# A change to a kernel

A Trainium2 kernel in raw Bass. Each change is traced through the code before it is run; then its result is given, and at the end why.

## The inputs

From the reference program:

~~~python
kernel_name = 'mk_conv_seq_d4_conv_nhwc128_d1afa3'
~~~

The reference program's inputs, by name, type and shape:

~~~text
x: float32 [4, 64, 64, 128]
L0_conv_qkv_w: float32 [128, 384]
L0_conv_qkv_b: float32 [384]
L0_conv_proj_w: float32 [128, 128]
L0_conv_proj_b: float32 [128]
L0_conv_rpb: float32 [4, 13, 13]
L0_conv_g1_w: float32 [128, 64]
L0_conv_g1_b: float32 [64]
L0_conv_g2_w: float32 [64, 1]
L0_conv_g2_b: float32 [1]
L1_conv_gn_scale: float32 [128]
L1_conv_gn_bias: float32 [128]
L1_conv_wq: float32 [128, 128]
L1_conv_bq: float32 [128]
L1_conv_wk: float32 [128, 128]
L1_conv_bk: float32 [128]
L1_conv_wv: float32 [128, 128]
L1_conv_bv: float32 [128]
L1_conv_wo: float32 [128, 128]
L1_conv_bo: float32 [128]
L2_conv_W_left: float32 [128, 128]
L2_conv_b_left: float32 [128]
L2_conv_W_right: float32 [128, 128]
L2_conv_b_right: float32 [128]
L2_conv_W_gate: float32 [128, 128]
L2_conv_b_gate: float32 [128]
L2_conv_W_eq: float32 [128, 128]
L2_conv_b_eq: float32 [128]
L2_conv_W_out: float32 [128, 128]
L2_conv_b_out: float32 [128]
L2_conv_ln_scale: float32 [128]
L2_conv_ln_bias: float32 [128]
L3_conv_Win: float32 [128, 512]
L3_conv_conv_w: float32 [256, 1, 3, 3]
L3_conv_conv_b: float32 [256]
L3_conv_Wxproj: float32 [256, 10]
L3_conv_dt_weight: float32 [4, 256, 8]
L3_conv_A_log: float32 [1024, 1]
L3_conv_D_param: float32 [1024]
L3_conv_dt_bias: float32 [1024]
L3_conv_gamma: float32 [256]
L3_conv_beta: float32 [256]
L3_conv_Wout: float32 [256, 128]
~~~

## The kernel

This version passes the check below. Parts that the changes do not touch are left out, as marked.

~~~python
from contextlib import ExitStack
import numpy as np
import concourse.bass as bass
from concourse import mybir
F32 = mybir.dt.float32
F32R = mybir.dt.float32r
ALU = mybir.AluOpType
ACT = mybir.ActivationFunctionType
AX = mybir.AxisListType
NI = 4
HW = 64
TOK = HW * HW
C = 128
def f32(t):
    return t.bitcast(F32)
class Stage:
    def __init__(self, nc, ctx, name):
        self.nc, self.ctx, self.name, self.sems = nc, ctx, name, []
    def sb(self, name, shape, dt=F32):
        return self.ctx.enter_context(self.nc.sbuf_tensor(f"{self.name}_{name}", shape, dt))
    def ps(self, name, shape, dt=F32):
        return self.ctx.enter_context(self.nc.psum_tensor(f"{self.name}_{name}", shape, dt))
    def sem(self, name):
        s = self.nc.alloc_semaphore(f"{self.name}_{name}")
        self.sems.append(s)
        return s
    def slots(self, name, n):
        return [self.sem(f"{name}{i}") for i in range(n)]
    def run(self, sync, tensor, scalar, vector, gpsimd):
# ... lines 30 to 35 left out
        self.nc.clear_and_free_semaphores(self.sems)
        self.nc.all_engine_barrier()
class Waits:
    def __init__(self, e):
        self.e, self.seen = e, {}
    def wait_ge(self, sem, value):
        if self.seen.get(sem.num, 0) < value:
            self.seen[sem.num] = value
            self.e.wait_ge(sem, value)
# ... lines 45 to 48 left out
def layer0(nc, io, vs, x1):
    with ExitStack() as ctx:
        P = Stage(nc, ctx, "l0")
        S32 = 32.0 ** -0.5
        NB = NI * 8
        N = NB * 4
# ... lines 55 to 79 left out
        psS = P.ps("S", [128, 3, 512])
# ... lines 81 to 83 left out
        psP = P.ps("P", [128, 512])
        kimg = kq[:, :, 3:11, :].rearrange("p a b (h w) -> p a (b h) w", w=HW)
        first, weights, bias_in = P.sem("first"), P.sem("weights"), P.slots("bias_in", 9)
# ... lines 87 to 89 left out
        early_full, P_full, S_full, T_full, R_full, Y_full, attended = (
            P.sem(x) for x in ("early_full", "P_full", "S_full", "T_full", "R_full", "Y_full", "attended"))
        hi_done, exped, opened_out, T_even, O_out = (P.sem(x) for x in ("hi_done", "exped", "opened_out", "T_even", "O_out"))
        prepared, early_free, scored, maxed, T_odd = (P.sem(x) for x in ("prepared", "early_free", "scored", "maxed", "T_odd"))
        summed, normed, gate_den, gated, y_done = P.sem("summed"), P.sem("normed"), P.sem("gate_den"), P.sem("gated"), P.sem("y_done")
        weighted, opening_in = P.sem("weighted"), P.sem("opening_in")
        P_free = P.sem("P_free")
        opened, based, spread = P.sem("opened"), P.sem("based"), P.sem("spread")
# ... lines 98 to 103 left out
        before = [("q", 0), ("k", 0), ("k", 1), ("v", 0), ("q", 1), ("v", 1), ("hide", 0), ("open", 0), ("hide", 1), ("open", 1), ("k", 2)]
# ... lines 105 to 121 left out
        def where(n):
            G, i = divmod(n, 4)
            b, rb = divmod(G, 8)
            r0, c0 = 8 * rb, 16 * i
            return b, r0, c0, min(max(r0 - 3, 0), 50), min(max(c0 - 3, 0), 42)
# ... lines 127 to 139 left out
        def sync(e):
# ... lines 141 to 143 left out
            def bring(n):
                b, r0, c0, kr, kc = where(n)
# ... lines 146 to 173 left out
        def gpsimd(e):
# ... lines 175 to 191 left out
            def bring(n):
                b, r0, c0, _, _ = where(n)
                if n >= 6:
                    w.wait_ge(y_done, n - 5)
                e.dma_start(xs[:, n % 6, :], io["x"][b, r0:r0 + 8, c0:c0 + 16, :]).then_inc(xs_in[n % 6], 16)
# ... lines 197 to 222 left out
            for n in range(N + 6):
# ... lines 224 to 227 left out
                if 0 <= n - 5 < N:
                    b, r0, c0, _, _ = where(n - 5)
                    w.wait_ge(y_done, n - 4)
                    e.dma_start(x1[b, r0:r0 + 8, c0:c0 + 16, :], ys[:, (n - 5) % 3, :]).then_inc(y_out[(n - 5) % 3], 16)
# ... lines 232 to 246 left out
        def tensor(e):
# ... lines 248 to 276 left out
            def score(n, h):
                b, r0, c0, kr, kc = where(n)
# ... lines 279 to 375 left out
        def vector(e):
# ... lines 377 to 406 left out
            def score(n, h):
                b, r0, c0, kr, kc = where(n)
                cls = 3 * {0: 0, 3: 1, 6: 2}[r0 - kr] + {0: 0, 3: 1, 6: 2}[c0 - kc]
# ... lines 410 to 468 left out
class Ahead:
    def __init__(self, nc, ctx):
        self.w = ctx.enter_context(nc.sbuf_tensor("ahead", [128, 2, 512], F32))[:]
        self.loaded = nc.alloc_semaphore("ahead_loaded")
# ... lines 473 to 479 left out
def layer1(nc, io, x1, x1t, x2, A):
    with ExitStack() as ctx:
        P = Stage(nc, ctx, "l1")
# ... lines 483 to 492 left out
        pr = P.sb("pr", [128, 5, TOK])
        qh, ql = P.sb("qh", [128, TOK], F32R), P.sb("ql", [128, TOK], F32R)
        kh, kl = P.sb("kh", [128, TOK], F32R), P.sb("kl", [128, TOK], F32R)
# ... lines 496 to 505 left out
        psS = P.ps("S", [128, 3, 512])
# ... lines 507 to 509 left out
        ident_in, x_first, weights, xc_in, xt_out = P.sem("ident_in"), P.slots("x_first", 4), P.sem("weights"), P.slots("xc_in", 2), P.slots("xt_out", 2)
        xs_in, y_out = P.slots("xs_in", 2), P.slots("y_out", 2)
        S_full, T_full, pv_done, F_full = P.sem("S_full"), P.sem("T_full"), P.sem("pv_done"), P.sem("F_full")
        S_free = P.slots("S_free", 3)
        split_hi, hi_done, exped, p_hi, o_out, rooted = (P.sem(x) for x in ("split_hi", "hi_done", "exped", "p_hi", "o_out", "rooted"))
        w_hi, w_lo, bob_done, stats, moments, affine = (P.sem(x) for x in ("w_hi", "w_lo", "bob_done", "stats", "moments", "affine"))
        maxed, p_lo, denom, y_done = (P.sem(x) for x in ("maxed", "p_lo", "denom", "y_done"))
        lo_done, biased = P.sem("lo_done"), P.sem("biased")
# ... lines 518 to 662 left out
        def tensor(e):
# ... lines 664 to 713 left out
            for step in steps:
# ... lines 715 to 721 left out
                U = step + 24
                if 0 <= U < STEPS:
                    b, (q, kc) = U // 256, divmod(U % 256, 8)
                    i = S_use["s", U][1]
# ... lines 726 to 729 left out
                    S_wait(w, "s", U)
# ... lines 731 to 841 left out
        def vector(e):
# ... lines 843 to 907 left out
            for step in steps:
# ... lines 909 to 917 left out
                U = step + 24
                if 0 <= U < STEPS:
                    (Q, kc), ks = divmod(U, 8), slice(512 * (U % 8), 512 * (U % 8) + 512)
                    s = Q % 5
                    u, bk, turn = S_use["s", U]
# ... lines 923 to 973 left out
def layer2(nc, io, x2, x3t, A, K, V):
    with ExitStack() as ctx:
        P = Stage(nc, ctx, "l2")
        N = 8 * NI
        P.sems.append(A.loaded)
        ident, wts, cols, bob = A.ident, A.wts, A.cols, A.bob
        x = K.planes[:].rearrange("p a b n -> p (a b n)")[:, 0:3 * TOK].rearrange("p (s t c) -> p s t c", s=3, t=32)
        win = K.planes[:, 1, 1, 0:512]
        raw, t1, t2, selr = (K.acc[:, 0, a:b] for a, b in ((0, 1024), (1024, 2048), (2048, 3072), (3072, 3328)))
        cA, cD, cm = K.cc[:, 0:8], K.cc[:, 8:16], K.cc[:, 16:18]
# ... lines 984 to 996 left out
        conv_weights, x_in, out = P.sem("conv_weights"), [P.slots(f"x_in{s}_", 2) for s in range(3)], P.slots("out", 2)
        x_first, ahead_in = P.slots("x_first", 4), P.slots("ahead_in", AHEAD)
        X_full, G_full, A_full, R_full, O_full = (P.sem(n) for n in ("X_full", "G_full", "A_full", "R_full", "O_full"))
        X_free, gated, rooted, normed = P.sem("X_free"), P.sem("gated"), P.sem("rooted"), P.sem("normed")
        ahead_hi = P.sem("ahead_hi")
        prepared, rows, sums, scaled, left, added, stats, moments, spread, inv, shift, ahead_lo = (
            P.sem(n) for n in ("prepared", "rows", "sums", "scaled", "left", "added", "stats", "moments", "spread", "inv", "shift", "ahead_lo"))
        biased, cleared, weighed = P.sem("biased"), P.sem("cleared"), P.sem("weighed")
# ... lines 1005 to 1201 left out
        def gpsimd(e):
            w = Waits(e)
            w.wait_ge(A.loaded, 208)
            for g in range(N):
# ... lines 1206 to 1210 left out
                    e.memset(f32(V.xh[:]), 0.0).then_inc(cleared, 1)
                if g == 4:
                    e.memset(f32(V.xl[:]), 0.0).then_inc(cleared, 1)
                if g == 6:
                    e.memset(V.xb[:], 0.0).then_inc(cleared, 1)
                if g == 8:
                    e.memset(f32(K.D[:]), 1.0).then_inc(cleared, 1)
                    w.wait_ge(conv_weights, 208)
                if g == 10:
                    e.tensor_copy(V.wh[:], win).then_inc(weighed, 1)
                    w.wait_ge(weighed, 1)
                    e.tensor_tensor(V.wl[:], win, f32(V.wh[:]), ALU.subtract).then_inc(weighed, 1)
                if g == 12:
                    e.tensor_tensor(V.tmp[:], V.tmp[:], win[:, 0:256].rearrange("p (a c) -> p a c", a=1).broadcast_to([128, 6, 256]), ALU.mult).then_inc(weighed, 1)
                if g == 14:
                    w.wait_ge(weighed, 3)
                    e.tensor_copy(V.th[:], V.tmp[:]).then_inc(weighed, 1)
                if g == 16:
                    w.wait_ge(weighed, 4)
                    e.tensor_tensor(V.tl[:], V.tmp[:], f32(V.th[:]), ALU.subtract).then_inc(weighed, 1)
                if g == 18:
                    e.tensor_copy(K.dtw[:], raw).then_inc(weighed, 1)
                    w.wait_ge(weighed, 6)
                    e.tensor_tensor(t1, raw, f32(K.dtw[:]), ALU.subtract).then_inc(weighed, 1)
                if g == 20:
                    w.wait_ge(weighed, 7)
                    e.tensor_scalar(t1, t1, cm[:, 0:1], None, ALU.mult).then_inc(weighed, 1)
                    e.tensor_scalar(t2, f32(K.dtw[:]), cm[:, 1:2], None, ALU.mult).then_inc(weighed, 1)
                if g == 22:
                    w.wait_ge(weighed, 9)
                    e.tensor_tensor(K.dtw[:], t1, t2, ALU.add).then_inc(weighed, 1)
                    e.tensor_copy(K.sel[:].rearrange("p a b -> p (a b)"), selr).then_inc(weighed, 1)
        P.run(sync, tensor, scalar, vector, gpsimd)
def directed(t, d):
    if d == 0:
        return t.rearrange("p (k l) -> p k l", k=8)
    if d == 1:
        return t[:, ::-1].rearrange("p (k l) -> p k l", k=8)
    v = t.rearrange("p (h w) -> p h w", w=HW)
    if d == 3:
        v = v[:, ::-1, ::-1]
    return v.rearrange("p h (k w) -> p k w h", k=8)
def part(t, d, c):
    v = directed(t, d)
    return v[:, c] if d >= 2 else v[:, c, :]
class Carried:
    def __init__(self, nc, ctx):
        tile = lambda name, shape, dt=F32: ctx.enter_context(nc.sbuf_tensor(f"l3_{name}", shape, dt))
        self.planes = tile("planes", [128, 2, 2, TOK])
        self.acc = tile("acc", [128, 2, TOK])
        self.D = tile("D", [128, TOK], F32R)
        self.dtw = tile("dtw", [128, NI * 256], F32R)
# ... lines 1263 to 1268 stand in the diff
        self.tmp = tile("tmp", [128, 6, 256])
        self.th, self.tl = tile("th", [128, 6, 256], F32R), tile("tl", [128, 6, 256], F32R)
        self.wh, self.wl = tile("wh", [128, 512], F32R), tile("wl", [128, 512], F32R)
        self.xb = tile("xb", [128, 4, 8, 66])
        self.ct = tile("ct", [128, 2, 3])
        self.xh, self.xl = tile("xh", [128, 66, 66], F32R), tile("xl", [128, 66, 66], F32R)
        self.wx = tile("wx", [128, 2, 28])
        self.cb = tile("cb", [128, 2])
        self.mk = tile("mk", [28, 2])
def turned(t, d):
    return t if d < 2 else t.rearrange("p (w h) -> p w h", h=64)
AHEAD = 3
def convolve(nc, x3t, zs, ub, at, A, K, V):
    with ExitStack() as ctx:
        P = Stage(nc, ctx, "l3a")
        N = 8 * NI
        zst = V.tmp[:].rearrange("p a b -> p (a b)").rearrange("p (s n) -> p s n", s=3)
        th, tl, wh, wl, xb, ct, xh, xl, wx, cb, mk = V.th, V.tl, V.wh, V.wl, V.xb, V.ct, V.xh, V.xl, V.wx, V.cb, V.mk
        xr = A.w
        dh, dm = P.sb("dh", [28, 512], F32R), P.sb("dm", [28, 2, 512], F32R)
        dl = P.sb("dl", [28, 512])
# ... lines 1290 to 1295 stand in the diff
        def u_of(g, h):
            return U[:, h, g % 3, :]
        ps = P.ps("c", [128, 5, 512])
        psD = P.ps("d", [128, 2, 512])
        x_in, d_out, z_out, u_out = P.slots("x_in", 2), P.slots("d_out", 2), P.slots("z_out", 3), P.slots("u_out", 3)
# ... lines 1301 to 1307 stand in the diff
        for g in range(N):
            for what in ("b0", "b1", "z0", "z1", "o0", "o1"):
                use[what, g] = len(use)
        def bank(what, g):
            return use[what, g] % 5, use[what, g] // 5
        def loads(g):
            b, ch = divmod(g, 8)
            return [8 * b + 7 + ch] * (b + 1 < NI and ch >= 1) + [8 * b + 15] * (ch == 7 and b + 1 < NI)
        def sync(e):
            w = Waits(e)
            def load(m):
                b, ch = divmod(m, 8)
                if m >= AHEAD + 2:
                    w.wait_ge(padded, m - AHEAD - 1)
                e.dma_start(xr[:, m % 2, :], x3t[b, :, 512 * ch:512 * ch + 512]).then_inc(x_in[m % 2], 16)
            def store_turned(b):
                w.wait_ge(turned_u, 16 * b + 16)
                for h in range(2):
                    e.dma_start(ub[1, h, b], planes[:, b % 2, h, :]).then_inc(K.turned_out[b % 2], 16)
            for m in range(AHEAD, 8):
                load(m)
            for g in range(N + 2):
                b, ch = divmod(g, 8)
                if b < NI:
                    for m in loads(g):
                        load(m)
                    for h in range(2):
                        z = 2 * g + h
                        i, turn = bank(f"z{h}", g)
                        w.wait_ge(free[i], turn + 1)
                        e.dma_start(zs[b, h, :, 512 * ch:512 * ch + 512], zst[:, z % 3]).then_inc(z_out[z % 3], 16)
                if 0 < g <= N:
                    bb, c0 = divmod(g - 1, 8)
                    w.wait_ge(d_done, g)
                    e.dma_start(f32(D[32 * bb:32 * bb + 28, 512 * c0:512 * c0 + 512]), f32(dm[:, (g - 1) % 2, :])).then_inc(d_out[(g - 1) % 2], 16)
                if g > N - 8 and g <= N:
                    c0 = (g - 1) % 8
                    for h in range(2):
                        w.wait_ge(skip_t, 2 * c0 + h + 1)
                        e.dma_start(at[h, :, 512 * (7 - c0):512 * (7 - c0) + 512], sk[:, h, :]).then_inc(skip_out[h], 16)
# ... lines 1348 to 1361 stand in the diff
        def tensor(e):
            w = Waits(e)
            def products(o, pairs):
                for j, (weight, pixels) in enumerate(pairs):
                    t = e.matmul(o, weight, pixels, start=(j == 0), stop=(j == len(pairs) - 1))
                return t
            def claim(what, g):
                i, turn = bank(what, g)
                if turn:
                    w.wait_ge(free[i], turn)
                return ps[:, i, :]
            def centre(g):
                b, ch = divmod(g, 8)
                if 8 * b + min(ch + 1, 7) >= AHEAD:
                    w.wait_ge(padded, 8 * b + min(ch + 1, 7) + 1 - AHEAD)
                rr = slice(8 * ch + 1, 8 * ch + 9)
                for h, what in enumerate(("b0", "b1", "z0", "z1")):
                    X = claim(what, g)
                    hs = slice(128 * h, 128 * h + 128)
                    products(X, [(wh[:, hs], xh[:, rr, 1:65]), (wl[:, hs], xh[:, rr, 1:65]), (wh[:, hs], xl[:, rr, 1:65])]).then_inc(full, 1)
            def outer(g, h):
                ch, hs = g % 8, slice(128 * h, 128 * h + 128)
                X = claim(f"o{h}", g)
                pairs = []
                for j in range(6):
                    rr, cc = slice(8 * ch + 2 * (j // 3), 8 * ch + 2 * (j // 3) + 8), slice(j % 3, j % 3 + 64)
                    pairs += [(th[:, j, hs], xh[:, rr, cc]), (tl[:, j, hs], xh[:, rr, cc]), (th[:, j, hs], xl[:, rr, cc])]
                products(X, pairs).then_inc(full, 1)
            def small(g):
                w.wait_ge(activated, 2 * g + 2)
                if g >= 2:
                    w.wait_ge(D_free, g - 1)
                products(psD[0:28, g % 2, :], [(wx[:, h, :], u_of(g, h)) for h in range(2)]).then_inc(D_full, 1)
            def spread(g):
                w.wait_ge(d_done, g + 1)
                if g:
                    w.wait_ge(times_B, 2 * g)
                e.matmul(psB[:], sel[0:28, 0, :], dm[:, g % 2, :], start=True, stop=True).then_inc(B_full, 1)
            for g in range(N + 2):
                if g < N:
                    centre(g)
                if g >= 2:
                    spread(g - 2)
                if g < N:
                    outer(g, 0)
                if 0 < g <= N:
                    small(g - 1)
                if g < N:
                    outer(g, 1)
        def scalar(e):
            w = Waits(e)
            def load(m):
                b, ch = divmod(m, 8)
                r = slice(8 * ch + 1, 8 * ch + 9)
                w.wait_ge(x_in[m % 2], 16 * ((m - AHEAD) // 2 + 1))
                if b:
                    w.wait_ge(full, use["o1", 8 * (b - 1) + min(ch + 1, 7)] + 1)
                e.activation(xh[:, r, 1:65], xr[:, m % 2, :].rearrange("p (r c) -> p r c", c=64), ACT.Copy).then_inc(padded_hi, 1)
            for m in range(AHEAD, 8):
                load(m)
            for g in range(N + 2):
                if g < N:
                    for h in range(2):
                        i, _ = bank(f"b{h}", g)
                        w.wait_ge(full, use[f"b{h}", g] + 1)
                        if g >= 2:
                            w.wait_ge(tapped, 4 * (g - 2) + 2 * h + 2)
                        e.activation(xb[:, (2 * g + h) % 4, :, 1:65], ps[:, i, :].rearrange("p (r c) -> p r c", c=64), ACT.Copy).then_inc(free[i], 1)
                    for h in range(2):
                        z = 2 * g + h
                        i, _ = bank(f"z{h}", g)
                        w.wait_ge(full, use[f"z{h}", g] + 1)
                        if z >= 3:
                            w.wait_ge(z_out[z % 3], 16 * (z // 3))
                        e.activation(zst[:, z % 3], ps[:, i, :], ACT.Silu).then_inc(free[i], 1)
                if 0 < g <= N:
                    for h in range(2):
                        u = u_of(g - 1, h)
                        w.wait_ge(tapped, 4 * (g - 1) + 2 * h + 2)
                        e.activation(u, u, ACT.Silu, bias=cb[:, h:h + 1]).then_inc(activated, 1)
                if g < N:
                    for m in loads(g):
                        load(m)
                if g >= 2:
                    b, ch = divmod(g - 2, 8)
                    for h in range(2):
                        w.wait_ge(times_B, 2 * (g - 2) + h + 1)
                        if b >= 2:
# ... lines 1450 to 1455 stand in the diff
                ch = m % 8
                r = slice(8 * ch + 1, 8 * ch + 9)
                w.wait_ge(padded_hi, m + 1 - AHEAD)
                e.tensor_tensor(xl[:, r, 1:65], xr[:, m % 2, :].rearrange("p (r c) -> p r c", c=64), f32(xh[:, r, 1:65]), ALU.subtract).then_inc(padded, 1)
            def taps(g, h):
                i, turn = bank(f"o{h}", g)
                bi, bt = bank(f"b{h}", g)
                u = u_of(g, h).rearrange("p (r c) -> p r c", c=64)
                if g >= 3:
                    w.wait_ge(u_out[g % 3], 16 * (g // 3))
                    w.wait_ge(turned_u, 2 * (g - 3) + h + 1)
                V = xb[:, (2 * g + h) % 4]
                w.wait_ge(full, use[f"o{h}", g] + 1)
                w.wait_ge(free[bi], bt + 1)
                e.scalar_tensor_tensor(u, V[:, :, 0:64], ct[:, h, 0:1], ps[:, i, :].rearrange("p (r c) -> p r c", c=64), ALU.mult, ALU.add).then_inc(free[i], 1)
                w.wait_ge(free[i], turn + 1)
                e.scalar_tensor_tensor(u, V[:, :, 1:65], ct[:, h, 1:2], u, ALU.mult, ALU.add).then_inc(tapped, 1)
                w.wait_ge(tapped, 4 * g + 2 * h + 1)
                e.scalar_tensor_tensor(u, V[:, :, 2:66], ct[:, h, 2:3], u, ALU.mult, ALU.add).then_inc(tapped, 1)
            def small(g):
                j = g % 2
                w.wait_ge(D_full, g + 1)
                e.tensor_copy(dh[:], psD[0:28, j, :]).then_inc(parts, 1)
                w.wait_ge(parts, 2 * g + 1)
                if g:
                    w.wait_ge(d_done, g)
                e.tensor_tensor(dl[:], psD[0:28, j, :], f32(dh[:]), ALU.subtract).then_inc(D_free, 1)
                w.wait_ge(D_free, g + 1)
                e.tensor_scalar(dl[:], dl[:], mk[:, 0:1], None, ALU.mult).then_inc(parts, 1)
                w.wait_ge(parts, 2 * g + 2)
                if g >= 2:
                    w.wait_ge(d_out[j], 16 * (g // 2))
                    w.wait_ge(B_full, g - 1)
                e.scalar_tensor_tensor(dm[:, j, :], f32(dh[:]), mk[:, 1:2], dl[:], ALU.mult, ALU.add).then_inc(d_done, 1)
            def scale(g):
                for h in range(2):
                    u = u_of(g, h)
                    w.wait_ge(B_full, g + 1)
                    w.wait_ge(skipped, 2 * g + h + 1)
                    e.tensor_tensor(u, psB[:], u, ALU.mult).then_inc(times_B, 1)
            for m in range(AHEAD, 8):
                load(m)
            for g in range(N + 2):
                if g < N:
                    taps(g, 0)
                if 0 < g <= N:
                    small(g - 1)
                if g >= 2:
                    scale(g - 2)
                if g < N:
                    taps(g, 1)
                    for m in loads(g):
                        load(m)
        def gpsimd(e):
            w = Waits(e)
            for g in range(N):
                b, ch = divmod(g, 8)
                for h in range(2):
                    o = part(acc[:, h, :], b, ch)
                    w.wait_ge(activated, 2 * g + h + 1)
                    if b == 0:
                        e.tensor_scalar(o, u_of(g, h), cD[:, h:h + 1], None, ALU.mult).then_inc(skipped, 1)
                    else:
                        w.wait_ge(skipped, 2 * g + h)
                        e.tensor_scalar(dv[:], u_of(g, h), cD[:, 2 * b + h:2 * b + h + 1], None, ALU.mult).then_inc(skip_v, 1)
                        w.wait_ge(skip_v, 2 * (g - 8) + h + 1)
                        e.tensor_tensor(o, o, turned(dv[:], b), ALU.add).then_inc(skipped, 1)
                    if b == NI - 1:
                        w.wait_ge(skipped, 2 * g + h + 1)
                        if ch:
                            w.wait_ge(skip_out[h], 16 * ch)
                        else:
                            w.wait_ge(padded, N - AHEAD)
                        e.tensor_copy(sk[:, h, ::-1].rearrange("p (w h) -> p w h", h=64), o).then_inc(skip_t, 1)
        P.run(sync, tensor, scalar, vector, gpsimd)
# ... lines 1531 to 1544 stand in the diff
        mean, bw, cg = flat[:, 768:896], flat[:, 896:1024], P.sb("cg", [128, 4])
        bn, mv, rs = P.sb("bn", [128, 2, 4, 6]), P.sb("mv", [128, 2, 4, 2]), P.sb("rs", [128, 2, 3, 4])
        psd = P.ps("d", [128, 2, 512])
        psL = P.ps("L", [128, 4, 512])
        psC = P.ps("C", [128, 2, 512])
        def y_of(f):
            s = (2 * f + M) % (2 * B)
            return tT[:, s:s + 2, :]
        ident_in, wide_in, u_in, z_in, y_out = P.sem("ident_in"), P.sem("wide_in"), P.slots("u_in", 6), P.slots("z_in", 4), P.slots("y_out", 4)
        skips_in = P.slots("skips_in", 2)
        weights, y_in, o_out = P.sem("weights"), P.slots("y_in", B), P.slots("o_out", 3)
        d_full, C_full, X_full, W_full, T_full, O_full = (P.sem(x) for x in ("d_full", "C_full", "X_full", "W_full", "T_full", "O_full"))
        soft, decayed = P.sem("soft"), P.sem("decayed")
        A_ready, rooted, scaled = P.sem("A_ready"), P.sem("rooted"), P.sem("scaled")
        zeroed, scanned, c_done, gated = (P.sem(x) for x in ("zeroed", "scanned", "c_done", "gated"))
        prepared, stats, moments, spread, inv = (P.sem(x) for x in ("prepared", "stats", "moments", "spread", "inv"))
        dued, added, biased = P.sem("dued"), P.sem("added"), P.sem("biased")
        order_P = [("P", i) for i in range(16 * NI * 2)]
        order_Q = [("Q", i) for i in range(16 * NI * 2)]
        units = order_P[:8] + [x for pair in zip(order_P[8:], order_Q) for x in pair] + order_Q[-8:]
        at = {x: m for m, x in enumerate(units)}
        def unit(m):
            s, i = units[m]
            return i // 32, i // 16 % 2, 2 * (i // 8 % 2) + (s == "Q"), i % 8
        def odd(m):
            return sum(s == "Q" for s, i in units[:m])
        def ends(k):
            return at["Q", 16 * k + 15]
        first, second, gates = {}, {}, {}
        for k in range(2 * NI):
            T0 = -(-ends(k) // B) * B + 4
            for i in range(4):
                T = T0 + B * i
                first[T], second[T + 1], gates[T + 2] = (8 * k + 2 * i,) * 3
                first[T + 2], second[T + 3], gates[T + 3] = (8 * k + 2 * i + 1,) * 3
        times = range(-1, M + N + 6)
        PREPARE = 4
        NARROW = 18
        def deltas(T):
            if T < 0:
                return range(B)
            b, r = divmod(T, B)
            m = B * b + B
            return [x for x in {2: (m, m + 1, m + 2), 3: (m + 3, m + 4, m + 5)}.get(r, ()) if x < M]
        order = []
        for T in times:
            order += [("d", m) for m in deltas(T)]
            if T == PREPARE:
                order.append(("W", 0))
            if T in first:
                order.append(("X", first[T]))
        use = {what: i for i, what in enumerate(order)}
        def sync(e):
            w = Waits(e)
            def load_y(f):
                n, c = divmod(f, 8)
                j = 16 * n + 8 + c
                w.wait_ge(y_out[j % 4], 16 * (j // 4 + 1))
                if f >= B:
                    w.wait_ge(O_full, f - B + 1)
                else:
                    w.wait_ge(dued, M - 2 * B + 2 * f + 2)
                    w.wait_ge(decayed, M - 2 * B + 2 * f + 2)
                e.dma_start(y_of(f), yz[n, :, :, 512 * c:512 * c + 512].rearrange("h p t -> p h t")).then_inc(y_in[f % B], 16)
            def load(m):
                n, h, a4, c = unit(m)
                c0 = 7 - c if n % 2 else c
                if m >= 6:
# ... lines 1613 to 1618 stand in the diff
                cs = slice(1024 * i, 1024 * i + 1024)
                e.dma_start(acc[:, h, cs], at_columns[h, :, cs]).then_inc(skips_in[h], 16)
            def wide_weights(n):
                rows, gone, none = (slice(32 * x, 32 * x + 32) for x in (n, n - 2, n - 1))
                w.wait_ge(d_full, at["Q", 32 * n - 33] + 1)
                e.dma_start(f32(dtwide[gone, n % 2, :]), f32(dtwide[none, n % 2, :])).then_inc(wide_in, 16)
                e.dma_start(f32(dtwide[rows, n % 2, :]), f32(dtw[rows, :])).then_inc(wide_in, 16)
            def store_turned(i):
                h, cs = i // 4, slice(1024 * (i % 4), 1024 * (i % 4) + 1024)
# ... lines 1628 to 1633 stand in the diff
            for m in range(6):
                load(m)
            w.wait_ge(zeroed, 2)
            for n in range(NI):
                rows = slice(32 * n, 32 * n + 32)
                if n < 2:
                    e.dma_start(f32(dtwide[rows, n, :]), f32(dtw[rows, :])).then_inc(wide_in, 16)
                e.dma_start(f32(selwide[rows, n, :]), f32(sel[rows, 1, :])).then_inc(wide_in, 16)
            e.dma_start(ident[:], io["ident"]).then_inc(ident_in, 16)
            for dst, src in ((cg[:, 0:2], io["L3_conv_gamma"].rearrange("(h p) -> p h", p=128)), (cg[:, 2:4], io["L3_conv_beta"].rearrange("(h p) -> p h", p=128)),
                             (wo[:], io["L3_conv_Wout"].rearrange("(h p) d -> p h d", p=128))):
                e.dma_start(dst, src, allow_slow_non_contiguous=True).then_inc(weights, 16)
            for T in times:
                for m in (6, 7) if T < 0 else (T + 8,) if T + 8 < M else ():
                    load(m)
                if T in (75, 139):
                    wide_weights(2 + T // 139)
                for h, T0 in enumerate((135, 167)):
                    if T0 <= T < T0 + 8 and (T - T0) % 2 == 0:
                        skips(h, (T - T0) // 2)
                i, late = divmod(T - 1, 3)
                if 0 <= i < 8 and not late:
                    store_turned(i)
                if T in (26, 27, 28):
                    fetch(T - 26)
                if T - 1 in gates:
                    j = gates[T - 1]
                    k, c = divmod(j, 8)
                    w.wait_ge(gated, j + 1)
                    e.dma_start(yz[k // 2, k % 2, :, 512 * c:512 * c + 512], tZ[:, j % 4, :]).then_inc(y_out[j % 4], 16)
                    if j + 3 < 16 * NI:
                        fetch(j + 3)
                f, late = divmod(T - M + 9, 2)
                if 0 <= f < B and not late:
                    load_y(f)
                f = T - M - 3
                if 0 <= f and f + B < N:
                    load_y(f + B)
                f = T - M - 5
                if 0 <= f < N:
                    n, c = divmod(f, 8)
                    w.wait_ge(biased, f + 1)
                    e.dma_start(out[n, 8 * c:8 * c + 8].rearrange("(t r) c d -> (r c) t d", r=2), tE[:, f % 3, :].rearrange("p (t c) -> p t c", t=4)).then_inc(o_out[f % 3], 16)
            for i in range(3):
                w.wait_ge(o_out[i], 16 * len(range(i, N, 3)))
        def tensor(e):
            w = Waits(e)
            def claim(what):
                i = use[what]
                if i >= 2:
                    last, x = order[i - 2]
                    if last == "W":
                        w.wait_ge(prepared, 6)
# ... lines 1687 to 1689 left out
            for T in times:
                if T + 1 < M:
                    n, h, a4, c = unit(T + 1)
                    if T >= 1:
                        w.wait_ge(c_done, T)
                    if T + 1 < NARROW:
                        rows = slice(32 * a4, 32 * a4 + 32)
                        e.matmul(psC[:, (T + 1) % 2, :], sel[rows, 1, :], part(D[rows, :], n, c), start=True, stop=True).then_inc(C_full, 1)
                    else:
                        w.wait_ge(wide_in, 96)
                        e.matmul(psC[:, (T + 1) % 2, :], selwide[:, a4, :], part(D[:], n, c), start=True, stop=True).then_inc(C_full, 1)
                for m in deltas(T):
                    n, h, a4, c = unit(m)
                    cols = slice(256 * a4 + 128 * h, 256 * a4 + 128 * h + 128)
                    if m < NARROW:
                        rows = slice(32 * n, 32 * n + 32)
                        e.matmul(claim(("d", m)), dtw[rows, cols], part(D[rows, :], a4, c), start=True, stop=True).then_inc(d_full, 1)
                    else:
                        w.wait_ge(wide_in, 96 + 32 * max(n - 1, 0))
                        e.matmul(claim(("d", m)), dtwide[:, n % 2, cols], part(D[:], a4, c), start=True, stop=True).then_inc(d_full, 1)
# ... lines 1710 to 1733 left out
                if 0 <= f < N:
                    w.wait_ge(y_in[f % B], 16 * (f // B + 1))
# ... lines 1736 to 1751 left out
        def scalar(e):
            w = Waits(e)
            for b in range(0, M, B):
                batch = range(b, min(b + B, M))
                for m in batch:
                    w.wait_ge(d_full, m + 1)
                    if m >= 2 * B:
                        w.wait_ge(dued, m - 2 * B + 1)
                    e.activation(tT[:, m % (2 * B), :], psd[:, use["d", m] % 2, :], ACT.Softplus).then_inc(soft, 1)
                if b == 0:
                    e.activation(cA, cA, ACT.Exp).then_inc(A_ready, 1)
                    w.wait_ge(A_ready, 1)
                    e.activation(cA, cA, ACT.Copy, scale=-1.0).then_inc(A_ready, 1)
                    w.wait_ge(A_ready, 2)
                for m in batch:
                    n, h, a4, c = unit(m)
                    w.wait_ge(soft, m + 1)
                    if m >= 4:
                        w.wait_ge(scanned, m - 3)
                    e.activation(psL[:, m % 4, :], tT[:, m % (2 * B), :], ACT.Exp, scale=cA[:, 2 * a4 + h:2 * a4 + h + 1]).then_inc(decayed, 1)
            for f in range(N + 2):
                if f < N:
                    w.wait_ge(spread, f + 1)
                    e.activation(rs[:, f % 2, 1, :], rs[:, f % 2, 0, :], ACT.Sqrt).then_inc(rooted, 1)
                f -= 1
                if 0 <= f < N:
                    w.wait_ge(O_full, f + 1)
                    w.wait_ge(inv, f + 1)
                    if f >= 3:
                        w.wait_ge(o_out[f % 3], 16 * (f // 3))
                    else:
                        w.wait_ge(added, M // 2)
                    for j in range(4):
                        t = e.activation(tE[:, f % 3, 128 * j:128 * j + 128], psC[:, f % 2, 128 * j:128 * j + 128], ACT.Copy, scale=rs[:, f % 2, 2, j:j + 1])
                    t.then_inc(scaled, 1)
        def vector(e):
            w = Waits(e)
            e.memset(f32(selwide[:]), 0.0).then_inc(zeroed, 1)
            e.memset(f32(dtwide[:]), 0.0).then_inc(zeroed, 1)
            for T in times:
                if 0 <= T < M:
                    n, h, a4, c = unit(T)
                    k = 2 * n + h
                    G = tU[:, T % 4, :]
                    last = at[units[T][0], units[T][1] - 1] if c else None
                    w.wait_ge(dued, T + 1)
                    w.wait_ge(decayed, T + 1)
                    if c:
                        w.wait_ge(scanned, last + 1)
                    e.tensor_tensor_scan(G, psL[:, T % 4, :], G, tU[:, last % 4, 511:512] if c else 0.0, ALU.mult, ALU.add).then_inc(scanned, 1)
                    if a4 % 2:
                        E = tE[:, odd(T) % 3, :]
                        if odd(T) >= 3:
                            w.wait_ge(added, odd(T) - 2)
                    elif a4 == 0:
                        E = part(planes[:, k % 2, 0, :], 0, c)
                        if k == 1:
                            w.wait_ge(K.turned_out[1], 160)
                        elif k:
# ... lines 1811 to 1816 stand in the diff
                    w.wait_ge(C_full, T + 1)
                    e.tensor_tensor(E, psC[:, T % 2, :], G, ALU.mult).then_inc(c_done, 1)
                if T == PREPARE - 2:
                    w.wait_ge(weights, 48)
                    for h in range(2):
                        e.tensor_scalar(gw[:, h, :], wo[:, h, :], cg[:, h:h + 1], None, ALU.mult).then_inc(prepared, 1)
                    e.memset(mean[:], 1.0 / 256).then_inc(prepared, 1)
                if T == PREPARE + 2:
                    w.wait_ge(W_full, 1)
                    b = use["W", 0] % 2
                    for h in range(2):
                        e.tensor_tensor(gc[:, h, :], gw[:, h, :], psd[:, b, 0:128], ALU.subtract).then_inc(prepared, 1)
                    e.tensor_copy(bw[:], psd[:, b, 128:256]).then_inc(prepared, 1)
                f = T - M - 2
                if 0 <= f < N:
                    w.wait_ge(T_full, f + 1)
                    for j in range(4):
                        e.bn_stats(bn[:, f % 2, j, :], psL[:, 2 * (f % 2) + j // 2, 256 * (j % 2):256 * (j % 2) + 256]).then_inc(stats, 1)
                    for j in range(4):
                        w.wait_ge(stats, 4 * f + j + 1)
                        e.bn_aggr(mv[:, f % 2, j, :], bn[:, f % 2, j, :]).then_inc(moments, 1)
                    w.wait_ge(moments, 4 * f + 4)
                    if f >= 2:
                        w.wait_ge(rooted, f - 1)
                    e.tensor_scalar(rs[:, f % 2, 0, :], mv[:, f % 2, :, 1], 1.0e-5, None, ALU.add).then_inc(spread, 1)
                f = T - M - 3
                if 0 <= f < N:
                    w.wait_ge(rooted, f + 1)
                    if f >= 2:
                        w.wait_ge(scaled, f - 1)
                    e.reciprocal(rs[:, f % 2, 2, :], rs[:, f % 2, 1, :]).then_inc(inv, 1)
                if T in gates:
                    j = gates[T]
                    w.wait_ge(z_in[j % 4], 16 * (j // 4 + 1))
                    w.wait_ge(X_full, j + 1)
                    e.tensor_tensor(tZ[:, j % 4, :], psd[:, use["X", j] % 2, :], tZ[:, j % 4, :], ALU.mult).then_inc(gated, 1)
        def gpsimd(e):
            w = Waits(e)
            for T in range(-2, M + 1):
                m = T - 1
                if 0 <= m < M and unit(m)[2] % 2:
                    n, h, a4, c = unit(m)
                    k = 2 * n + h
                    E = tE[:, odd(m) % 3, :]
                    w.wait_ge(c_done, m + 1)
                    if a4 == 1:
                        o = part(planes[:, k % 2, 0, :], 1, c)
                        e.tensor_tensor(o, o, E, ALU.add).then_inc(added, 1)
                    else:
                        if k >= 2:
                            w.wait_ge(X_full, 8 * (k - 2) + 8)
                        o = part(planes[:, k % 2, 1, :], 3, c)
                        e.tensor_tensor(o, part(columns[:], 1, c).rearrange("p (w h) -> p w h", h=64), E.rearrange("p (w h) -> p w h", h=64), ALU.add).then_inc(added, 1)
                m = T + 2
                if m < M:
                    n, h, a4, c = unit(m)
# ... lines 1873 to 1877 left out
                    u = U[:, m % 6, ::-1] if n % 2 else U[:, m % 6, :]
                    e.tensor_tensor(tU[:, m % 4, :], tT[:, m % (2 * B), :], u, ALU.mult).then_inc(dued, 1)
            for f in range(N):
                w.wait_ge(prepared, 6)
                w.wait_ge(scaled, f + 1)
                o = tE[:, f % 3, :].rearrange("p (t c) -> p t c", t=4)
# ... lines 1884 to 1911 left out
def layout(inputs):
    a = {k: np.asarray(v) for k, v in inputs.items()}
    a["xT"] = np.ascontiguousarray(a["x"].reshape(NI, TOK, C).transpose(0, 2, 1))
# ... lines 1915 to 1932 left out
    a["xB"] = np.ascontiguousarray(a["xT"].reshape(NI, C, 8, 8, 4, 16).transpose(0, 1, 2, 4, 3, 5).reshape(NI, C, TOK))
# ... lines 1934 to 1938 left out
def program(nc, io, out):
    x1 = nc.dram_tensor("x1", [NI, HW, HW, C], F32).ap()
    x1t = nc.dram_tensor("x1t", [NI, C, TOK], F32).ap()
    x2 = nc.dram_tensor("x2", [NI, HW, HW, C], F32).ap()
    x3t = nc.dram_tensor("x3t", [NI, C, TOK], F32).ap()
    vs = nc.dram_tensor("vs", [NI, HW, HW, C], F32).ap()
    ub = nc.dram_tensor("ub", [2, 2, NI, C, TOK], F32).ap()
    zs = nc.dram_tensor("zs", [NI, 2, C, TOK], F32).ap()
    at = nc.dram_tensor("at", [2, C, TOK], F32).ap()
    yz = nc.dram_tensor("yz", [NI, 2, C, TOK], F32).ap()
    layer0(nc, io, vs, x1)
    with ExitStack() as ctx:
        A = Ahead(nc, ctx)
        layer1(nc, io, x1, x1t, x2, A)
        K = Carried(nc, ctx)
        with ExitStack() as before:
            V = Kernels(nc, before)
            layer2(nc, io, x2, x3t, A, K, V)
            convolve(nc, x3t, zs, ub, at, A, K, V)
        scan(nc, io, zs, yz, ub, at, out, A, K)
# ... lines 1959 to 1972 left out
~~~

## The check

Each version is built for the chip and then run in the instruction-level simulator with its race detector on. The run must end, and the outputs must be finite and agree with the reference within bounds. A version can fail by a data race, a semaphore race, a deadlock, NaN or inf, wrong values, a read of memory that it has not written, or a refusal by the build. The simulator fills memory that was never written with NaN and refuses most reads of bytes that still belong to an earlier tile. The race detector takes semaphore waits and drains, with what follows from them, as order. Queue order serves between TensorE's matmuls and transposes, except in the row-tile case below; on another engine it does not order a compute instruction's write after an earlier compute instruction's read, whatever the distance. It also counts as data races, when nothing orders them, two engines on one PSUM bank and 32-partition quadrant, reads included; two matmuls from different row tiles of one tiling mode into one bank and quadrant; and two Pool instructions in which different Q7 cores both read or both write the same 16 partitions, the cores being counted from each operand's start partition. A wait on an engine's compute instruction covers its earlier compute instructions. Most reads of SBUF or PSUM bytes last written under another tensor's name are refused, padding included.

## Change 1, to the kernel above

~~~diff
--- before.py
+++ after.py
@@ -1263,6 +1263,7 @@
         self.sel = tile("sel", [128, 2, 128], F32R)
         self.cc = tile("cc", [128, 24])
         self.turned_out = [nc.alloc_semaphore(f"l3_turned_out{i}") for i in range(2)]
+        self.last_u = nc.alloc_semaphore("l3_last_u")
 class Kernels:
     def __init__(self, nc, ctx):
         tile = lambda name, shape, dt=F32: ctx.enter_context(nc.sbuf_tensor(f"l3_{name}", shape, dt))
@@ -1290,6 +1291,7 @@
         sk = xr
         U = P.sb("u", [128, 2, 3, 512])
         dv = P.sb("dv", [128, 512])
+        table = P.sb("table", [128, 1])
         psB = P.ps("b", [128, 512])
         planes, acc, D, sel = K.planes, K.acc, K.D, K.sel
         cD = K.cc[:, 8:16]
@@ -1301,7 +1303,7 @@
         skip_out = P.slots("skip_out", 2)
         full, D_full, B_full = P.sem("full"), P.sem("D_full"), P.sem("B_full")
         free = P.slots("free", 5)
-        padded_hi, activated, turned_u = (P.sem(n) for n in ("padded_hi", "activated", "turned_u"))
+        padded_hi, activated, turned_u, table_in = (P.sem(n) for n in ("padded_hi", "activated", "turned_u", "table_in"))
         padded, tapped, parts, D_free, d_done, times_B = (P.sem(n) for n in ("padded", "tapped", "parts", "D_free", "d_done", "times_B"))
         skip_v, skipped, skip_t = P.sem("skip_v"), P.sem("skipped"), P.sem("skip_t")
         use = {}
@@ -1348,14 +1350,14 @@
                 if g >= 2:
                     bb, c0 = divmod(g - 2, 8)
                     w.wait_ge(times_B, 2 * (g - 2) + 2)
-                    e.dma_start(ub[0, :, bb, :, 512 * c0:512 * c0 + 512].rearrange("h p t -> p h t"), U[:, :, (g - 2) % 3, :]).then_inc(u_out[(g - 2) % 3], 16)
+                    e.dma_start(ub[0, :, bb, :, 512 * c0:512 * c0 + 512].rearrange("h p t -> p h t"), U[:, :, (g - 2) % 3, :]).then_inc(u_out[(g - 2) % 3] if g - 2 < N - 1 else K.last_u, 16)
                     if g >= 3 and (g - 3) % 8 == 7:
                         store_turned((g - 3) // 8)
             for s in range(2):
                 w.wait_ge(d_out[s], 16 * N // 2)
             for s in range(3):
                 w.wait_ge(z_out[s], 16 * len(range(s, 2 * N, 3)))
-                w.wait_ge(u_out[s], 16 * len(range(s, N, 3)))
+                w.wait_ge(u_out[s], 16 * len(range(s, N - 1, 3)))
             for s in range(2):
                 w.wait_ge(skip_out[s], 128)
             w.wait_ge(K.turned_out[0], 64)
@@ -1450,6 +1452,7 @@
                             w.wait_ge(K.turned_out[b % 2], 32 * (b // 2))
                         o = planes[:, b % 2, h, :].rearrange("p (w h) -> p w h", h=64)[:, :, 8 * ch:8 * ch + 8]
                         e.activation(o, u_of(g - 2, h).rearrange("p (r c) -> p c r", c=64), ACT.Copy).then_inc(turned_u, 1)
+            e.activation(table[:], K.cc[:, 0:1], ACT.Softplus).then_inc(table_in, 1)
         def vector(e):
             w = Waits(e)
             def load(m):
@@ -1531,14 +1534,14 @@
 def scan(nc, io, zs, yz, ub, at_columns, out, A, K):
     with ExitStack() as ctx:
         P = Stage(nc, ctx, "l3b")
-        P.sems += K.turned_out
+        P.sems += K.turned_out + [K.last_u]
         M, B, N = 64 * NI, 6, 8 * NI
         planes, acc, D, dtw, sel = K.planes, K.acc, K.D, K.dtw, K.sel
         cA = K.cc[:, 0:8]
         ident = P.sb("ident", [128, 128])
-        tT, tU, tE, tZ = P.sb("dt", [128, 2 * B, 512]), P.sb("du", [128, 4, 512]), P.sb("E", [128, 3, 512]), P.sb("z", [128, 4, 512])
+        columns, tZ = P.sb("columns", [128, TOK]), P.sb("z", [128, 4, 512])
+        tT, tU, tE = P.sb("dt", [128, 2 * B, 512]), P.sb("du", [128, 4, 512]), P.sb("E", [128, 3, 512])
         U = P.sb("u", [128, 6, 512])
-        columns = P.sb("columns", [128, TOK])
         dtwide, selwide = P.sb("dtwide", [128, 2, 1024], F32R), P.sb("selwide", [128, NI, 128], F32R)
         flat = A.w.rearrange("p a b -> p (a b)")
         wo, gw, gc = (flat[:, 256 * k:256 * k + 256].rearrange("p (h d) -> p h d", h=2) for k in range(3))
@@ -1613,6 +1616,8 @@
                     w.wait_ge(dued, m - 5)
                 if n == 2:
                     w.wait_ge(K.turned_out[1], 160)
+                if a4 == 3:
+                    w.wait_ge(K.last_u, 16)
                 e.dma_start(U[:, m % 6, :], ub[n // 2, h, a4, :, 512 * c0:512 * c0 + 512]).then_inc(u_in[m % 6], 16)
             def skips(h, i):
                 w.wait_ge(X_full, 8 * (2 + h) + 8)
@@ -1628,6 +1633,7 @@
                 e.dma_start(ub[1, h, 3, :, cs], planes[:, 1, h, cs]).then_inc(K.turned_out[1], 16)
             def fetch(j):
                 k, c = divmod(j, 8)
+                w.wait_ge(K.last_u, 16)
                 if j >= 4:
                     w.wait_ge(y_out[j % 4], 16 * (j // 4))
                 e.dma_start(tZ[:, j % 4, :], zs[k // 2, k % 2, :, 512 * c:512 * c + 512]).then_inc(z_in[j % 4], 16)
@@ -1811,6 +1817,7 @@
                             w.wait_ge(X_full, 8 * (k - 2) + c + 1)
                     else:
                         E = part(columns[:], 0, c)
+                        w.wait_ge(K.last_u, 16)
                         if k:
                             w.wait_ge(added, 16 * k - c)
                     w.wait_ge(scanned, T + 1)
~~~

### Trace

1. Hunks in order.
   - `Carried` gains the semaphore `last_u`.
   - `convolve` gains `table` [128,1] after `dv`, and the semaphore `table_in`.
   - The u store for unit g-2 = 31 increments `K.last_u` instead of `u_out[1]`, and the closing waits on `u_out` count N-1 units.
   - Scalar ends with a Softplus of `K.cc[:, 0:1]` into `table`.
   - `scan` adopts `K.last_u` for clearing and moves `columns` and `tZ` ahead of `tT, tU, tE, U`.
   - `load` waits on `last_u` when a4 == 3, `fetch` waits always, and vector waits before its first use of `columns`.

2. `u_out` counts. Units 0..30 use `u_out[g % 3]`: slot 0 has 0,3,..,30 = 11, slot 1 has 1,..,28 = 10, slot 2 has 2,..,29 = 10. `16 * len(range(s, N - 1, 3))` with N = 32 gives 176, 160, 160. `taps(31)` waits for `u_out[1]` at 16*(31//3) = 160, which is met by units 1..28. The counts agree, so no hang arises here.

3. `last_u` as a semaphore. It has one increment of 16, from one DMA. It is absent from l3a's `P.sems`, so it survives that stage's clear. Every wait asks for the full 16. It is cleared at the end of l3b, after the engines that wait on it. The order inside `run` is left out (lines 30 to 35), but its printed end clears and then does `all_engine_barrier`. No second increment can meet the wait.

4. The DRAM side. The late DMA writes `ub[0, :, 3, :, 3584:4096]`. In `load`, the source is `ub[n // 2, h, a4, ...]`, so only a4 == 3 with n//2 == 0 touches it. `if a4 == 3: w.wait_ge(K.last_u, 16)` comes before that DMA on the same sequencer. This read-after-write closes with that line.

5. The table activation. `table` is a 4-byte SBUF write. The input `K.cc[:, 0:1]` is the later `cA` and was filled before scan uses it (the lines filling it are left out; scan already reads it as is). Nothing in convolve's printed code writes `cc`. Softplus reads fp32 from SBUF, which is legal. `table_in` has no waiter. scan rewrites cA only after the stage barrier. Nothing fails here.

6. Space, in bytes per partition, at convolve's peak.
   - ahead: 4096.
   - Carried: 65536 + 32768 + 16384 + 4096 + 1024 + 96 = 119904.
   - Kernels: 6144*3 + 2048*2 + 8448 + 24 + 17424*2 + 224 + 8 + 8 = 66088.
   - l3a: 2048 + 4096 + 2048 + 12288 + 2048 + 4 = 22532.
   - The sum is 212620. The Trainium skill's SBUF page leaves about 208 KiB = 212992 after the descriptor scratch.
   - Rounding each tensor to 32 bytes adds 8+16+16+24+24+28 = 116, giving 212736, which fits with about 100 to spare. Rounding to 64 bytes gives 212992, which is right at about 208 KiB. No refusal is shown.

7. The SBUF source of the late DMA. It reads `U[:, :, (g - 2) % 3, :]`, which is slot 31 % 3 = 1 for both h, in tensor `l3a_u`. The stage no longer waits for it. The barrier orders engines, and the skill's DMA page makes the completion semaphore the only sign that a DMA has finished. So the read is still open when l3a and Kernels are freed and scan allocates there. Question: which scan tensors cover those bytes, and do their first writes all follow `last_u`?

8. Offsets are counted from the end of Carried, with 32-byte rounding and allocation in code order.
   - Kernels ends at 66176. dh ends at 68224, dm at 72320 and dl at 74368, so `l3a_u` is 74368..86656.
   - The h stride is 3*2048 = 6144. Slot 1 of h=0 is 76416..78464, and slot 1 of h=1 is 82560..84608.

9. scan's layout from the same base.
   - ident ends at 512, columns at 16896, tZ at 25088, tT at 49664, tU at 57856, tE at 64000, U at 76288, dtwide at 84480, selwide at 86528.
   - So `columns` and `tZ`, the guarded tensors, lie over the old tmp/th/tl/wh/wl/xb area and not over `l3a_u`.
   - The late DMA's source lies in `dtwide` (76416..78464 and 82560..84480) and in `selwide` (84480..84608).

10. Is this sensitive to rounding? With no rounding the slots start at 76328 and 82472, and with 64 bytes at 76608 and 82752. Both still fall in dtwide. A stack growing downward mirrors both layouts, and since slot 1 is the middle slot of each h, the same depths are hit. The allocator itself is not printed, so this rests on freed space being reused in order.

11. First writes to those bytes. Vector in scan begins `e.memset(f32(selwide[:]), 0.0).then_inc(zeroed, 1)` and `e.memset(f32(dtwide[:]), 0.0).then_inc(zeroed, 1)`, with no wait before either. Vector's first `K.last_u` wait comes later, at a4 == 2 right after `E = part(columns[:], 0, c)`. Did anything in convolve cover the DMA indirectly? Sync's closing waits are `d_out`, `z_out`, `u_out` (units up to 30), `skip_out` and `K.turned_out[0]`. None is incremented by the last u store. The DMAs behind those waits were all issued before it, so their completion proves nothing about it. The memsets therefore write bytes that an unfinished DMA may still be reading.

12. The remaining scan writers. scan's `U` ends at 76288, below slot 1, so its early loads touch slot 0 only, which unit 30's `u_out[0]` = 176 covers. Sync's dtwide and selwide DMAs follow `zeroed` >= 2, with no `last_u` wait before them for m in 0..5: `order_P` fills units 0..7, whose a4 is 0. They are unordered against the late read too. The `fetch` and `columns` waits are harmless and sit on the wrong buffers.

13. Ranking. The counts, the DRAM order and the space sum hold. The write-after-read between vector's unguarded memsets of `selwide` and `dtwide` and the last u store exists on every schedule and comes at scan's start, ahead of any wrong value it could cause. The forecast is a data race. The doubt is a placement rule that would lay `columns` or `tZ` over `l3a_u`.

Verdict before the run: it fails with a data race (chance of passing: 21 in 100).

### Result

The version failed with a data race.

~~~text
RaceCondition: Single-core race (core 0)
WRITE(l3b_selwide) without proper synchronization with prior op READ(l3a_u) that updates l3_last_u to 16, but this WRITE only waited on l3_last_u >= 0 since its last clear or decrement (32 increments before that are not counted). The prior op is SDMA packets on HWDGE queue of SP (qSPDynamicHW) engines 0,1,2,3,4,5,6,7,8,9,10,11,12,13,14,15 (#1196 on engine 0).
Prior Instruction I-47031 :  SP DMACopy wait:S[l3a_times_B]>=64 out=[dt.float32@ub_set+1576448:[[4096, 128], [2097152, 2], [1, 512]]] in=[dt.float32@l3a_u_set+512:[[3072, 128], [1536, 2], [1, 512]]] queue=qSPDynamicHW mode=Copy oob_is_err=True cce_op=AluOpType.bypass single_packet=False ant_dge_precooked=True  update:S[l3_last_u]+=16
Current Instruction I-55735 : DVE Memset out=[dt.float32@l3b_selwide_set:[[512, 128], [1, 512]]] mode=Const constant=0  update:S[l3b_zeroed]++1
~~~

## Trying a fix

Step 11 found it. The run's WRITE(l3b_selwide) is vector's first memset; the READ(l3a_u) is the last u store, which alone raises l3_last_u to 16. Vector must wait for that 16 before both memsets, which also covers the sync DMAs behind `zeroed`.

~~~diff
--- before.py
+++ after.py
@@ -1793,4 +1793,5 @@
         def vector(e):
             w = Waits(e)
+            w.wait_ge(K.last_u, 16)
             e.memset(f32(selwide[:]), 0.0).then_inc(zeroed, 1)
             e.memset(f32(dtwide[:]), 0.0).then_inc(zeroed, 1)
~~~

Both memsets now follow the full 16 of the late store, and sync's writes of `selwide` and `dtwide` follow through `zeroed`. The DMA was issued in convolve and needs nothing from scan, so no deadlock arises. No count or space changes. The remaining risk is another early writer over slot 1 of `l3a_u`; scan's `U` ends at 76288 by step 9, only 128 bytes below 76416. Chance of passing: 90 in 100.

The patched version passed the check.

The run confirms that waiting for `last_u` before both memsets removes the race, and it shows no second fault; the patched version was not run on a chip. The patch cures the fault. It gives up the overlap of the last u store with vector's start in scan, and with sync's DMAs behind `zeroed`. The later vector wait before `columns` becomes idle. Another allocation order, one that lays a guarded tensor over the source bytes, might also serve.

## Why change 1 failed

The deciding rule is in the Trainium skill's DMA page: only the full completion increment shows that a DMA has finished. The stage's barrier joins engines, not the DMA. By that rule a chip is exposed too: zeros could reach `ub` in place of u (not run). In the original kernel, sync's closing `u_out` waits in convolve covered all N units and so protected the memsets.

The trace in hindsight. The forecast was right. Steps 7 to 9 and 11 decided it, and they hold. Recounting gives the same source ranges, scan layout, 212620-byte total and `u_out` counts of 11, 10 and 10. The layout rested on a guess about the allocator, admitted in step 10; the failing run supports it. The result also settles the space doubt in step 6, since the build went through. The `dtwide` writes in steps 11 and 12 are not named by the message; in the patched version they follow the same wait, directly on vector and through `zeroed` on sync.

To carry over. When a stage's last DMA is left in flight and its wait moves into the next stage, find the next stage's tensors that lie over the DMA's source bytes and check that each write to those bytes is ordered after the DMA's completion, by a wait of its own engine or through another semaphore. Readers and writers of the DMA's destination need the same check. A wait that its engine reaches only after those writes does not help, and reordering allocations alone can break or restore the match.
